# A change to a kernel

A Trainium2 kernel in raw Bass for eight cores. Each change is traced through the code before it is run; then its result is given, and at the end why.

## The inputs

From the reference program:

~~~python
kernel_name = 'mk_seq_preln_d1_jaxref_2048_1e8b78'
def setup_inputs(seed: int = 0):
    np.random.seed(seed)
    _w = jnp.asarray
    def _L0_attn_setup():
        import jax, jax.numpy as jnp
        import numpy as np
        B, S, D, H, DK, DL, DR = (2, 2048, 2048, 16, 128, 512, 64)
        EPS = 1e-06
        def _rmsnorm(x, w):
            return x * jax.lax.rsqrt(jnp.mean(x * x, axis=-1, keepdims=True) + EPS) * w
        def _rope_tables(seq_len, d):
            quarter = d // 4
            freq = (1.0 / 10000.0) ** jnp.linspace(0.0, 1.0, quarter, dtype=jnp.float32)
            freq = jnp.concatenate([freq, jnp.zeros((quarter,), jnp.float32)])
            theta = jnp.arange(seq_len, dtype=jnp.float32)[:, None] * freq[None, :]
            return (jnp.cos(theta), jnp.sin(theta))
        def _apply_rope(x, cos, sin):
            half = x.shape[-1] // 2
            x1, x2 = (x[..., :half], x[..., half:])
            c = cos[None, None, :, :]
            s = sin[None, None, :, :]
            y1 = x1 * c + x2 * s
            y2 = -x1 * s + x2 * c
            return jnp.concatenate([y1, y2], axis=-1)
        key = jax.random.key(seed)
        ks = jax.random.split(key, 9)
        w = lambda k, sh: jax.random.normal(k, sh, jnp.float32) * 0.02
        return {'x': jax.random.normal(ks[0], (B, S, D), jnp.float32), 'wq': w(ks[1], (D, H * DK)), 'w_kv_down': w(ks[2], (D, DL)), 'w_k_rope': w(ks[3], (DL, H * DR)), 'w_k_nope': w(ks[4], (DL, H * (DK - DR))), 'wv': w(ks[5], (DL, H * DK)), 'wo': w(ks[6], (H * DK, D)), 'q_norm_w': jnp.ones((DK,), jnp.float32), 'k_norm_w': jnp.ones((DK,), jnp.float32)}
    _L0_attn_in = _L0_attn_setup()
    def _L0_ffn_setup():
        import jax, jax.numpy as jnp
        import numpy as np
        D_MODEL = 2048
        D_FF = 8192
        BATCH = 4
        SEQ = 2048
        MAX_EXP = 4
        NUM_BITS = 8
        C_CHUNKS = 2
        SCALE = 0.1
        def _pow2_ternary(key, out_dim, in_dim, max_exp):
            k1, k2 = jax.random.split(key)
            t = jax.random.randint(k1, (out_dim, in_dim), -1, 2).astype(jnp.float32)
            e = jax.random.randint(k2, (out_dim, in_dim), 0, max_exp + 1).astype(jnp.float32)
            return t * jnp.exp2(-e)
        def _lookup_act(h):
            total_bits = NUM_BITS * C_CHUNKS
            qmax = 2 ** (total_bits - 1) - 1
            qmin = -2 ** (total_bits - 1)
            q = jnp.clip(jnp.round(h / SCALE), qmin, qmax)
            return jax.nn.gelu(q * SCALE)
        key = jax.random.key(seed)
        kx, k1, k2 = jax.random.split(key, 3)
        x = jax.random.normal(kx, (BATCH, SEQ, D_MODEL), dtype=jnp.float32)
        W1 = _pow2_ternary(k1, D_FF, D_MODEL, MAX_EXP)
        W2 = _pow2_ternary(k2, D_MODEL, D_FF, MAX_EXP)
        return {'x': x, 'W1': W1, 'W2': W2}
    _L0_ffn_in = _L0_ffn_setup()
    _d = {
        "L0_attn_x": _L0_attn_in["x"],
        "L0_attn_wq": _L0_attn_in["wq"],
        "L0_attn_w_kv_down": _L0_attn_in["w_kv_down"],
        "L0_attn_w_k_rope": _L0_attn_in["w_k_rope"],
        "L0_attn_w_k_nope": _L0_attn_in["w_k_nope"],
        "L0_attn_wv": _L0_attn_in["wv"],
        "L0_attn_wo": _L0_attn_in["wo"],
        "L0_attn_q_norm_w": _L0_attn_in["q_norm_w"],
        "L0_attn_k_norm_w": _L0_attn_in["k_norm_w"],
        "L0_ffn_W1": _L0_ffn_in["W1"],
        "L0_ffn_W2": _L0_ffn_in["W2"],
    }
    _x0 = _d["L0_attn_x"]
    _d["L0_attn_x"] = jax.random.normal(jax.random.fold_in(jax.random.key(seed), 1), (8, 2048, 2048), dtype=_x0.dtype)
    del _x0
    return _d
~~~

## The kernel

This version passes the check below. Parts that the changes do not touch are left out, as marked.

~~~python
import contextlib
import numpy as np
import concourse.bass as bass
import concourse.mybir as mybir
from concourse.alu_op_type import AluOpType as OP
from concourse.bass_utils import run_bass_kernel_spmd
F32 = mybir.dt.float32
BF16 = mybir.dt.bfloat16
AF = mybir.ActivationFunctionType
AX = mybir.AxisListType.X
S, D, H, DK, DL, DFF = 2048, 2048, 16, 128, 512, 8192
M32 = float(np.float32(1.5 * 2 ** 23))
M64 = float(1.5 * 2 ** 52)
PI_LO = float(np.nextafter(np.float32(np.pi), np.float32(0.0)))
INV_2PI = float(np.float32(1.0 / (2.0 * np.pi)))
C2PI_HI = 6.28125
C2PI_LO = float(2.0 * np.pi - 6.28125)
EXP_ROOM = 75.0
LAST = 639
PERM = list(range(0, 16)) + list(range(32, 48)) + list(range(16, 32)) + list(range(48, 128))
FREQ = [float(f) for f in
        np.float32(1.0 / 10000.0) ** np.linspace(0.0, 1.0, 16, dtype=np.float32)]
BASE = 16512
# ... lines 24 to 26 left out
MISC = R34 + 65536
def steps():
    out = []
    for g in range(4):
        for qb in range(4):
            for hh in range(4):
                for kt in range(4 * qb + 4):
                    out.append((g, qb, hh, kt))
    return out
STEPS = steps()
UNIT_END = [n for n, (g, qb, hh, kt) in enumerate(STEPS) if kt == 4 * qb + 3]
def unit_of(n):
    g, qb, hh, kt = STEPS[n]
    return g * 16 + qb * 4 + hh
def diag_of(n):
    g, qb, hh, kt = STEPS[n]
    return kt - 4 * qb
DIAG_UPTO = [sum(1 for m in range(n + 1) if diag_of(m) >= 0) for n in range(640)]
def kb_of(i):
    if i < 6:
        return (-26, -22, -18, -14, -6, -2)[i]
    if i < 8:
        return 4 + 5 * (i - 6)
    if i < 16:
        return 15 + 8 * (i - 8)
    return 80 + 9 * (i - 16)
KB = {kb_of(i): i for i in range(64)}
K_SQ, K_V, K_RED, K_RS = 1, 2, 3, 4
def k_norm(i):
    return kb_of(i) + (6 if i < 6 else 8)
def k_tr(i):
    return kb_of(i) + (8 if i < 6 else 11)
NORM_AT = {k_norm(i): i for i in range(64)}
IT0 = -28
QKV0 = 57
def its_of(n):
    return range(IT0 + 4 * (n - QKV0), IT0 + 4 * (n - QKV0) + 4)
TSEQ = sorted([(k_tr(i), 0, i) for i in range(64)] +
              [(UNIT_END[u] + 6, 1, u) for u in range(64)])
TIDX = {(kind, i): e for e, (it, kind, i) in enumerate(TSEQ)}
TAT = {}
for _e, (_it, _kind, _i) in enumerate(TSEQ):
    TAT.setdefault(_it, []).append((_kind, _i))
QSEQ = [(r // 8, 8 * hf + r % 8) for hf in range(2) for r in range(16)] + \
       [(g, tc) for g in (2, 3) for tc in range(16)]
QEND = [max(n for n in range(64) if QSEQ[n][0] == g) for g in range(4)]
TILES = []
# ... lines 74 to 77 left out
TPOS = {x: m for m, x in enumerate(TILES)}
QBANK = [(0, 1, 4, 5)[TPOS["q", n] % 4] for n in range(64)]
LBANK = [(0, 1, 4, 5)[TPOS["l", i] % 4] for i in range(16)]
LN_TR = {m: m + 2 for m in range(6)} | {9 + 2 * k: 8 + k for k in range(8)}
LN_PREP = {m: m + 3 for m in range(5)} | {6 + 2 * k: 8 + k for k in range(8)}
NPRE, NRING = 4, 12
def w_index(tb, part, k):
    return tb * 128 + part * 64 + k
def a_pos(fc):
    if fc < 16:
        return 32 + fc
    if fc < 48:
        return fc - 16
    return fc
def build_nc():
    nc = bass.Bass("TRN2", target_bir_lowering=False)
    def din(name, shape):
        return nc.dram_tensor(name, shape, F32, kind="ExternalInput").ap()
    x_h = din("x", [S, D])
    wkv_h = din("wkvp", [128, 16, 512])
    wq_h = din("wqp", [4, 128, 16, 512])
    wk_h = din("wkp", [128, 4, 2048])
    wv_h = din("wvp", [128, 4, 2048])
# ... lines 101 to 106 left out
    kwr_h = din("kwr", [1, DK])
    out_h = nc.dram_tensor("out", [S, D], F32, kind="ExternalOutput").ap()
    w1b_h = nc.dram_tensor("w1b", [64, 128, 2048], BF16, kind="Internal").ap()
    w2b_h = nc.dram_tensor("w2b", [64, 128, 2048], BF16, kind="Internal").ap()
    x2_h = nc.dram_tensor("x2s", [S, D], F32, kind="Internal").ap()
    def sb(name, shape, dt, off):
        return nc.alloc_sbuf_tensor_at(name, [128] + shape, dt, offset=off).ap()
    qT = sb("qT", [16, 2048], BF16, R2)
    xa = [sb(f"xa{i}", [2048], F32, R2 + 32768 + 8192 * i) for i in range(3)]
    lna = [sb(f"lna{i}", [2048], BF16, R2 + 57344 + 4096 * i) for i in range(2)]
    tb_pos = sb("tb_pos", [16], F32, R2)
    tb_fr = sb("tb_fr", [16], F32, R2 + 64)
    tb_ang = sb("tb_ang", [16, 16], F32, R2 + 1024)
    tb_u = sb("tb_u", [256], F32, R2 + 2048)
    tb_a = sb("tb_a", [256], F32, R2 + 3072)
    tb_b = sb("tb_b", [256], F32, R2 + 4096)
    tb_k = sb("tb_k", [256], F32, R2 + 5120)
    tb_r = sb("tb_r", [256], F32, R2 + 6144)
    tb_s = sb("tb_s", [256], F32, R2 + 7168)
    tb_h = sb("tb_h", [256], F32, R2 + 8192)
    tb_one = sb("tb_one", [4], F32, R2 + 9216)
    ln1T = sb("ln1T", [16, 16, 128], BF16, R1)
    kT = [sb("kT0", [4, 2048], BF16, R1), sb("kT1", [4, 2048], BF16, R1 + 32896)]
    vt = [sb("v0", [16, 4, 129], BF16, R1 + 16384), sb("v1", [16, 4, 129], BF16, R1 + 49280)]
    xd = [sb(f"xd{i}", [2048], F32, R1 + 8192 * i) for i in range(3)]
    lnd = [sb(f"lnd{i}", [2048], BF16, R1 + 24576 + 4096 * i) for i in range(2)]
    act = sb("act", [64, 512], BF16, R1)
    wpre = [sb(f"wpre{i}", [2048], BF16, R1 + 49152 + 4096 * i) for i in range(NPRE)]
    latT = sb("latT", [4, 2048], BF16, R34)
    wkv = sb("wkv", [16, 512], BF16, R34 + 16384)
    wk = sb("wk", [4, 2048], BF16, R34 + 16384)
    wq = [sb("wq0", [16, 512], BF16, R34 + 32768), sb("wq1", [16, 512], BF16, R34 + 49152)]
    wv = sb("wv", [4, 2048], BF16, R34 + 32768)
    wo = [sb("wo0", [16, 512], BF16, R34 + 49152)] + \
         [sb(f"wo{i}", [16, 512], BF16, R34 + 16384 * (i - 1)) for i in range(1, 4)]
    wr = [sb(f"wr{i}", [2048], BF16, R34 + 4096 * i) for i in range(NRING)]
    xr = [sb(f"xr{i}", [512], F32, R34 + 49152 + 2048 * i) for i in range(8)]
    ident = sb("ident", [128], BF16, MISC)
    tri = sb("tri", [128], BF16, MISC + 256)
    ck = sb("ck", [16, 16], F32, MISC + 512)
    sk = sb("sk", [16, 16], F32, MISC + 1536)
    Z = MISC + 2560
    cq = sb("cq", [16, 2, 16], F32, Z)
    sq = sb("sq", [16, 2, 16], F32, Z + 2048)
    pt = [sb(f"pt{i}", [512], BF16, Z + 1024 * i) for i in range(4)]
    qn = [sb(f"qn{i}", [4, 128], BF16, Z + 4096 + 1024 * i) for i in range(2)]
    avt = [sb(f"avt{i}", [4, 128], BF16, Z + 4096 + 1024 * i) for i in range(2)]
    rt1 = sb("rt1", [4, 2, 16], F32, Z + 6144)
    rt2 = sb("rt2", [4, 2, 16], F32, Z + 6656)
    ktoka = [sb(f"ktoka{i}", [4, 128], BF16, Z + 7168 + 1024 * i) for i in range(2)]
    ktokb = [sb(f"ktokb{i}", [4, 128], BF16, R34 + 49152 + 1024 * i) for i in range(4)]
    ktok = [ktoka[i % 2] if i < 6 else ktokb[i % 4] for i in range(64)]
    KFREE = [None if i < 2 or 6 <= i < 10 else i - 2 if i < 6 else i - 4 for i in range(64)]
    ksq = sb("ksq", [4, 128], F32, Z + 9216)
    t1 = [sb(f"t1{i}", [512], F32, Z + 2048 * i) for i in range(2)]
    t2 = [sb(f"t2{i}", [512], F32, Z + 4096 + 2048 * i) for i in range(2)]
    V0 = Z + 11264
    sqj = sb("sqj", [4, 128], BF16, V0 + 1056)
    bn = [sb(f"bn{i}", [4, 6], F32, V0 + 0 + 96 * i) for i in range(2)]
    mv = [sb(f"mv{i}", [2], F32, V0 + 192 + 32 * i) for i in range(2)]
    sd = [sb(f"sd{i}", [1], F32, V0 + 256 + 32 * i) for i in range(2)]
    rr = [sb(f"rr{i}", [1], F32, V0 + 320 + 32 * i) for i in range(2)]
    nm = [sb(f"nm{i}", [1], F32, V0 + 384 + 32 * i) for i in range(2)]
    qss = [sb(f"qss{i}", [4], F32, V0 + 448 + 32 * i) for i in range(2)]
    qsd = [sb(f"qsd{i}", [4], F32, V0 + 512 + 32 * i) for i in range(2)]
    qr = [sb(f"qr{i}", [4], F32, V0 + 576 + 32 * i) for i in range(2)]
    kss = [sb(f"kss{i}", [4], F32, V0 + 640 + 32 * i) for i in range(2)]
    krs = [sb(f"krs{i}", [4], F32, V0 + 704 + 32 * i) for i in range(2)]
    rl = sb("rl", [4], F32, V0 + 768)
    kwc = sb("kwc", [1], F32, V0 + 800)
    qwc = sb("qwc", [1], F32, V0 + 832)
    nb = sb("nb", [1], F32, V0 + 864)
    eps1 = sb("eps1", [1], F32, V0 + 896)
    eps2 = sb("eps2", [1], F32, V0 + 928)
    epsq = sb("epsq", [1], F32, V0 + 960)
    half = sb("half", [4], F32, V0 + 992)
    kms = sb("kms", [4], F32, V0 + 1024)
    qwb = sb("qwb", [128], F32, Z + 7168)
    kwb = sb("kwb", [128], F32, Z + 7680)
    qkm = sb("qkm", [2], F32, Z + 8192)
    bnd = sb("bnd", [1], F32, Z + 8224)
    def view(ap, off, dims):
        return bass.AP(ap.tensor, ap.offset + off, [[ap.ap[0][0], 128]] + dims)
    with contextlib.ExitStack() as stk:
        bank = [stk.enter_context(nc.psum_tensor(f"b{i}", [128, 512], F32))[:, :]
                for i in range(8)]
        bankh = [b.bitcast(BF16) for b in bank]
        def sem(name):
            return stk.enter_context(nc.semaphore(name))
        def sems(name, n):
            return [stk.enter_context(nc.semaphore(f"{name}{i}")) for i in range(n)]
        d_sm = sem("d_sm")
        d_xa = sems("d_xa", 3)
        d_kv = sem("d_kv")
        d_wq = sems("d_wq", 4)
        d_wk = sem("d_wk")
        d_wv = sem("d_wv")
        d_wo = sems("d_wo", 4)
        d_c = sems("d_c", 16)
        d_xd = sems("d_xd", 3)
        d_xs = sems("d_xs", 3)
        d_w = sems("d_w", NRING)
        d_wp = sems("d_wp", NPRE)
        d_xr = sems("d_xr", 8)
        d_o = sems("d_o", 8)
        s_fill = sem("s_fill")
        s_cst = sem("s_cst")
        s_ang = sem("s_ang")
        s_sin = sem("s_sin")
        s_bnd = sem("s_bnd")
        s_bsq = sem("s_bsq")
        s_nb = sem("s_nb")
        s_ones = sem("s_ones")
        s_st = sem("s_st")
        s_sd = sem("s_sd")
        s_rn = sem("s_rn")
        s_ln = sem("s_ln")
        s_lT = sem("s_lT")
        s_lE = sem("s_lE")
        s_lF = sem("s_lF")
        s_m2 = sem("s_m2")
        s_r2 = sem("s_r2")
        s_n2 = sem("s_n2")
        s_a2 = sem("s_a2")
        s_T2 = sem("s_T2")
        s_E2 = sem("s_E2")
        s_lat = sem("s_lat")
        s_latE = sem("s_latE")
        s_Q = sem("s_Q")
        s_qss = sem("s_qss")
        s_qsd = sem("s_qsd")
        s_qn = sem("s_qn")
        s_qro = sem("s_qro")
        s_qT = sem("s_qT")
        s_qE = sem("s_qE")
        s_K = sem("s_K")
        s_V = sem("s_V")
        s_kc = sem("s_kc")
        s_ksq = sem("s_ksq")
        s_kred = sem("s_kred")
        s_kms = sem("s_kms")
        s_krs = sem("s_krs")
        s_kro = sem("s_kro")
        s_vE = sem("s_vE")
        s_T = sem("s_T")
        s_TE = sem("s_TE")
        s_S = sem("s_S")
        s_exp = sem("s_exp")
        s_msk = sem("s_msk")
        s_av = sem("s_av")
        s_avE = sem("s_avE")
        s_wo = sem("s_wo")
        s_woE = sem("s_woE")
        s_w = sem("s_w")
        s_f1a = sem("s_f1a")
        s_f1b = sem("s_f1b")
        s_gel = sem("s_gel")
        s_f2 = sem("s_f2")
        s_f2E = sem("s_f2E")
        def sync_prog(sy):
            sy.dma_start(out=qwb, in_=bass.AP(qwr_h.tensor, 0, [[0, 128], [1, 128]])
                         ).then_inc(d_sm, 16)
            sy.dma_start(out=xa[0], in_=x_h[0:128, :]).then_inc(d_xa[0], 16)
            for c in range(1, 16):
                if c >= 3:
                    sy.wait_ge(s_ln, c - 2)
                sy.dma_start(out=xa[c % 3], in_=x_h[c * 128:(c + 1) * 128, :]
                             ).then_inc(d_xa[c % 3], 16)
            sy.wait_ge(s_av, 480)
            for c in range(3):
                sy.dma_start(out=xd[c], in_=x_h[c * 128:(c + 1) * 128, :]).then_inc(d_xd[c], 16)
            sy.wait_ge(d_c[0], 128)
            sy.wait_ge(s_av, 640)
            for w in range(NPRE):
                sy.dma_start(out=wpre[w], in_=w1b_h[w]).then_inc(d_wp[w], 16)
            for c in range(16):
                sy.wait_ge(s_woE, 4 * c + 4)
                sy.dma_start(out=x2_h[c * 128:(c + 1) * 128, :], in_=xd[c % 3]
                             ).then_inc(d_xs[c % 3], 16)
                if c + 3 < 16:
                    sy.wait_ge(s_a2, c + 1)
                    sy.wait_ge(d_xs[c % 3], 16 * (c // 3 + 1))
                    sy.dma_start(out=xd[c % 3], in_=x_h[(c + 3) * 128:(c + 4) * 128, :]
                                 ).then_inc(d_xd[c % 3], 16)
            for c in range(3):
                sy.wait_ge(d_xs[c], 16 * len(range(c, 16, 3)))
            sy.wait_ge(s_wo, 64)
            for w in range(NPRE, 512):
                tb, part, k = w // 128, w % 128 // 64, w % 64
                r = w - NPRE
                if tb == 0 and k % 8 == 0:
                    sy.wait_ge(d_c[part * 8 + k // 8], 128)
                if r >= NRING:
                    sy.wait_ge(s_w, w - NRING + 1)
                if part == 1 and k % 16 == 4:
                    dq = k // 16
                    for tcl in range(4):
                        m = (tb * 4 + dq) * 4 + tcl
                        if m >= 8:
                            sy.wait_ge(d_o[m % 8], 16 * (m // 8))
                        row = (tb * 4 + tcl) * 128
                        sy.dma_start(out=xr[m % 8],
                                     in_=x2_h[row:row + 128, dq * 512:(dq + 1) * 512]
                                     ).then_inc(d_xr[m % 8], 16)
                src = (w1b_h if part == 0 else w2b_h)[k]
                sy.dma_start(out=wr[r % NRING], in_=src).then_inc(d_w[r % NRING], 16)
            for i in range(8):
                sy.wait_ge(d_o[i], 16 * 8)
        def gpsimd_prog(g):
            def load_cast(out, in_, sm):
                g.dma_start(out=out, in_=in_, max_dma_last_dim=8192).then_inc(sm, 16)
            def cast_batch(b):
                if b >= 3:
                    g.wait_ge(d_c[b - 3], 128)
                src, dst, k0 = (w1_h, w1b_h, 8 * b) if b < 8 else (w2_h, w2b_h, 8 * (b - 8))
                for k in range(k0, k0 + 8):
                    g.dma_start(out=dst[k], in_=src[k]).then_inc(d_c[b], 16)
            def load_halves(out, in_, sm):
                for p in range(2):
                    load_cast(out[:, 8 * p:8 * p + 8, :], in_[:, 8 * p:8 * p + 8, :], sm)
            load_halves(wq[0], wq_h[0], d_wq[0])
            g.iota(tb_pos, pattern=[[128, 16]], base=0, channel_multiplier=1,
                   allow_small_or_imprecise_dtypes=True)
            for f in range(16):
                g.memset(tb_fr[:, f:f + 1], FREQ[f])
            g.memset(tb_one, 1.0)
            g.memset(eps1, 1e-5)
            g.memset(eps2, 1e-7)
            g.memset(epsq, 1e-6)
            g.memset(half, -0.5)
            g.memset(ident, 1.0)
            g.memset(tri, 1.0).then_inc(s_fill, 1)
            g.wait_ge(s_fill, 1)
            g.affine_select(ident, ident, pattern=[[-1, 128]], compare_op=OP.is_equal, fill=0.0,
                            base=0, channel_multiplier=1)
            g.affine_select(tri, tri, pattern=[[1, 128]], compare_op=OP.is_ge, fill=0.0,
                            base=0, channel_multiplier=-1).then_inc(s_cst, 1)
            g.wait_ge(d_sm, 64)
            g.memset(qwc[0:32, :], 1.0).then_inc(s_cst, 1)
            g.wait_ge(d_wq[0], 32)
            load_halves(wkv, wkv_h, d_kv)
            g.wait_ge(d_kv, 32)
            load_halves(wq[1], wq_h[1], d_wq[1])
            g.wait_ge(s_ln, 16)
            cast_batch(0)
            g.wait_ge(s_Q, 19)
            cast_batch(1)
            g.wait_ge(s_Q, QEND[0] + 1)
            load_halves(wq[0], wq_h[2], d_wq[2])
            g.wait_ge(s_lat, 16)
            load_cast(wk, wk_h, d_wk)
            g.wait_ge(s_Q, QEND[1] + 1)
            load_halves(wq[1], wq_h[3], d_wq[3])
            g.wait_ge(s_Q, 34)
            cast_batch(2)
            g.wait_ge(s_Q, 40)
            cast_batch(3)
            g.wait_ge(s_Q, QEND[2] + 1)
            load_cast(wv, wv_h, d_wv)
            g.wait_ge(s_Q, 53)
            cast_batch(4)
            g.wait_ge(s_Q, 57)
            g.memset(vt[0][:, :, :, 128:129], 1.0).then_inc(s_ones, 1)
            def key_part(it):
                if it - K_SQ in KB:
                    i = KB[it - K_SQ]
                    g.wait_ge(s_kc, i + 1)
                    if i >= 1:
                        g.wait_ge(s_kred, i)
                    g.tensor_tensor(ksq, ktok[i], ktok[i], OP.mult).then_inc(s_ksq, 1)
                if it - K_RS in KB:
                    i = KB[it - K_RS]
                    g.wait_ge(s_kred, i + 1)
                    g.tensor_scalar(kms, kss[i % 2], 128.0 * 1e-6, None, OP.add).then_inc(s_kms, 1)
                    g.wait_ge(s_kms, i + 1)
                    g.tensor_tensor(krs[i % 2], kms, half, OP.pow).then_inc(s_krs, 1)
            for it in range(IT0, 0):
                key_part(it)
            g.wait_ge(s_Q, 64)
            g.memset(vt[1][:, :, :, 128:129], 1.0).then_inc(s_ones, 1)
            for it in range(0, 643):
                key_part(it)
                if it % 43 == 20 and 5 + it // 43 < 16:
                    cast_batch(5 + it // 43)
                if it == 518:
                    g.wait_ge(s_T, TIDX[0, 63] + 1)
                    g.wait_ge(s_V, 64)
                    for q in range(4):
                        load_cast(wo[q], wo_h[q], d_wo[q])
        def rope(v, buf, ct, st, tc):
            xv = view(buf, 0, [[128, 4], [16, 2], [1, 16]])
            v.tensor_tensor(rt1, xv, ct, OP.mult)
            v.tensor_tensor(rt2, xv, st, OP.mult)
            v.drain()
            v.tensor_tensor(buf[:, :, 0:16], rt1[:, :, 0, :], rt2[:, :, 1, :], OP.add)
            return v.tensor_tensor(buf[:, :, 16:32], rt1[:, :, 1, :], rt2[:, :, 0, :], OP.subtract)
        def vector_prog(v):
            v.wait_ge(s_cst, 1)
            v.tensor_scalar(tb_one[:, 1:2], tb_one[:, 0:1], M64, -M64, OP.add, OP.add)
            v.tensor_tensor(tb_ang, view(tb_pos, 0, [[1, 16], [0, 16]]),
                            view(tb_fr, 0, [[0, 16], [1, 16]]), OP.mult)
            v.drain()
            ang = view(tb_ang, 0, [[1, 256]])
            v.tensor_scalar(tb_one[:, 2:3], tb_one[:, 1:2], -1.0, 1.0, OP.mult, OP.add)
            v.tensor_scalar(tb_u, ang, INV_2PI, None, OP.mult)
            v.drain()
            v.tensor_scalar(tb_a, tb_u, M32, -M32, OP.add, OP.add)
            v.tensor_scalar(tb_b, tb_u, M64, -M64, OP.add, OP.add)
            v.drain()
            v.scalar_tensor_tensor(tb_k, tb_a, tb_one[:, 2:3], tb_b, OP.mult, OP.add)
            v.drain()
            v.scalar_tensor_tensor(tb_a, tb_k, -C2PI_HI, ang, OP.mult, OP.add)
            v.drain()
            v.scalar_tensor_tensor(tb_b, tb_k, -C2PI_LO, tb_a, OP.mult, OP.add)
            v.drain()
            v.tensor_scalar(tb_r, tb_b, PI_LO, -PI_LO, OP.min, OP.max).then_inc(s_ang, 1)
            def stats(c):
                v.wait_ge(d_xa[c % 3], 16 * (c // 3 + 1))
                for j in range(4):
                    v.bn_stats(bn[c % 2][:, j, :], xa[c % 3][:, 512 * j:512 * j + 512])
                v.drain()
                v.bn_aggr(mv[c % 2], bn[c % 2]).then_inc(s_st, 1)
            def factors(c):
                v.wait_ge(s_sd, c + 1)
                v.reciprocal(rr[c % 2], sd[c % 2])
                v.drain()
                v.scalar_tensor_tensor(nm[c % 2], mv[c % 2][:, 0:1], -1.0, rr[c % 2],
                                       OP.mult, OP.mult).then_inc(s_rn, 1)
            def ln_copy(c):
                v.wait_ge(s_lT, 2 * c + 1)
                v.tensor_copy(view(ln1T, c * 2048, [[1, 1024]]), bankh[6]).then_inc(s_lE, 1)
            stats(0)
            stats(1)
            factors(0)
            stats(2)
# ... lines 442 to 456 left out
            def bound_squared():
                v.tensor_tensor(qwb, qwb, qwb, OP.mult)
                v.tensor_tensor(kwb, kwb, kwb, OP.mult)
                v.drain()
                v.tensor_reduce(qkm[:, 0:1], qwb, axis=AX, op=OP.max)
                v.tensor_reduce(qkm[:, 1:2], kwb, axis=AX, op=OP.max)
                v.drain()
                v.tensor_tensor(bnd, qkm[:, 0:1], qkm[:, 1:2], OP.mult).then_inc(s_bnd, 1)
            def exp_bias():
                v.wait_ge(s_bsq, 1)
                v.tensor_scalar(nb, nb, -1.0, EXP_ROOM, OP.mult, OP.add)
                v.drain()
                v.tensor_scalar(nb, nb, 0.0, None, OP.min).then_inc(s_nb, 1)
            def q_post(n):
                g, tc = QSEQ[n]
                v.wait_ge(s_qsd, n + 1)
                v.reciprocal(qr[n % 2], qsd[n % 2])
                v.drain()
                if n >= 2:
                    v.wait_ge(s_qT, n - 1)
                v.tensor_tensor(qn[n % 2], view(bank[QBANK[n]], 0, [[128, 4], [1, 128]]),
                                view(qr[n % 2], 0, [[1, 4], [0, 128]]), OP.mult).then_inc(s_qn, 1)
                v.drain()
                rope(v, qn[n % 2], view(cq, tc * 32, [[0, 4], [16, 2], [1, 16]]),
                     view(sq, tc * 32, [[0, 4], [16, 2], [1, 16]]), tc).then_inc(s_qro, 1)
            def q_copy(n):
                g, tc = QSEQ[n]
                v.wait_ge(s_qT, n + 1)
                v.tensor_scalar(qT[:, 4 * g:4 * g + 4, tc * 128:(tc + 1) * 128],
                                view(bankh[2 + n % 2], 0, [[128, 4], [1, 128]]), qwc, None,
                                OP.mult).then_inc(s_qE, 1)
            def key_part(it):
                if it - K_RED in KB:
                    i = KB[it - K_RED]
                    g, kt = i // 16, i % 16
                    if g >= 2 and kt == 0:
                        v.wait_ge(s_av, 160 * (g - 1))
                    v.wait_ge(s_V, i + 1)
# ... lines 495 to 511 left out
            def key_copy(i):
                g, kt = i // 16, i % 16
                v.wait_ge(s_T, TIDX[0, i] + 1)
                v.tensor_scalar(kT[g % 2][:, :, kt * 128:(kt + 1) * 128],
                                view(bankh[7], 0, [[128, 4], [1, 128]]), kwc, None,
                                OP.mult).then_inc(s_TE, 1)
            def out_copy(u):
                g, qb, hh = u // 16, u // 4 % 4, u % 4
                v.wait_ge(s_T, TIDX[1, u] + 1)
                v.tensor_copy(qT[:, 4 * g + hh, qb * 512:(qb + 1) * 512], bankh[7][:, 0:512]
                              ).then_inc(s_TE, 1)
            def key_steps(its):
                for it in its:
                    key_part(it)
                    for kind, i in TAT.get(it, []):
                        key_copy(i)
# ... lines 528 to 548 left out
            def av_out(u):
                b = 2 + 2 * (u % 2)
                if u >= 2:
                    v.wait_ge(s_T, TIDX[1, u - 2] + 1)
                else:
                    v.wait_ge(s_qT, 64)
                v.wait_ge(s_av, UNIT_END[u] + 1)
# ... lines 556 to 563 left out
            for it in range(0, 644):
                if it < 2:
                    q_copy(62 + it)
                if 1 <= it <= 640 and diag_of(it - 1) >= 0:
                    n = it - 1
                    c0 = 128 * diag_of(n)
# ... lines 570 to 575 left out
                for kind, i in TAT.get(it, []):
                    if kind == 0:
                        key_copy(i)
                    else:
                        out_copy(i)
            def factors2(c):
                v.wait_ge(s_r2, c + 1)
                v.reciprocal(rr[c % 2], sd[c % 2])
                v.drain()
                v.scalar_tensor_tensor(nm[c % 2], mv[c % 2][:, 0:1], -1.0, rr[c % 2],
                                       OP.mult, OP.mult).then_inc(s_n2, 1)
            def ln_copy2(c):
                for p in range(2):
                    v.wait_ge(s_T2, 2 * c + p + 1)
                    v.tensor_copy(qT[:, 8 * p:8 * p + 8, c * 128:(c + 1) * 128],
                                  view(bankh[6 + p], 0, [[128, 8], [1, 128]])).then_inc(s_E2, 1)
            for c in range(16):
# ... lines 593 to 602 left out
                if c == 0:
                    out_copy(63)
                else:
                    ln_copy2(c - 1)
                factors2(c)
            def f1_out(tb, fc):
                k = tb * 64 + fc
                v.wait_ge(s_w, w_index(tb, 0, fc) + 1)
                v.tensor_scalar(t1[k % 2], bank[4 * (tb % 2) + fc % 4], M32, -M32, OP.add, OP.add
                                ).then_inc(s_f1a, 1)
                v.drain()
                if k >= 2:
                    v.wait_ge(s_gel, k - 1)
                v.tensor_scalar(t2[k % 2], t1[k % 2], 32767.0, -32768.0, OP.min, OP.max
                                ).then_inc(s_f1b, 1)
            for tb in range(4):
                for fc in range(64):
                    f1_out(tb, fc)
                    if tb == 0 and fc == 3:
                        ln_copy2(15)
                for dq in range(4):
                    b0 = (4 - 4 * (tb % 2)) if dq % 2 == 0 else 4 * (tb % 2)
                    for tcl in range(4):
                        m = (tb * 4 + dq) * 4 + tcl
                        if tcl < 3:
                            v.wait_ge(s_f2, 3 * (tb * 4 + dq) + tcl + 1)
                        else:
                            v.wait_ge(s_w, w_index(tb, 1, dq * 16 + 15) + 1)
                        v.wait_ge(d_xr[m % 8], 16 * (m // 8 + 1))
                        v.tensor_tensor(xr[m % 8], bank[b0 + tcl], xr[m % 8], OP.add
                                        ).then_inc(s_f2E, 1)
        def scalar_prog(s):
# ... lines 635 to 641 left out
            def root(c):
                s.wait_ge(s_st, c + 1)
                s.activation(sd[c % 2], mv[c % 2][:, 1:2], AF.Sqrt, bias=eps1).then_inc(s_sd, 1)
            def apply(c):
                s.wait_ge(s_rn, c + 1)
                if c >= 2:
                    s.wait_ge(s_lT, 2 * (c - 2) + 2)
                s.activation(lna[c % 2], xa[c % 3], AF.Identity, scale=rr[c % 2], bias=nm[c % 2]
                             ).then_inc(s_ln, 1)
            def ln_copy(c):
                s.wait_ge(s_lT, 2 * c + 2)
                s.activation(view(ln1T, c * 2048 + 1024, [[1, 1024]]), bankh[7], AF.Copy
                             ).then_inc(s_lF, 1)
# ... lines 655 to 662 left out
            def key_part(it):
                if it in KB:
                    i = KB[it]
                    s.wait_ge(s_K, i + 1)
                    if KFREE[i] is not None:
                        s.wait_ge(s_T, TIDX[0, KFREE[i]] + 1)
                    s.activation(view(ktok[i], 0, [[1, 512]]), bank[6], AF.Copy
                                 ).then_inc(s_kc, 1)
            def latent_copy(i):
                tb, dl = i // 4, i % 4
                s.wait_ge(s_lat, i + 1)
                s.activation(latT[:, dl, tb * 512:tb * 512 + 512], bank[LBANK[i]], AF.Copy
                             ).then_inc(s_latE, 1)
            def q_root(n):
                s.wait_ge(s_Q, n + 1)
                if n >= 2:
                    s.wait_ge(s_qn, n - 1)
                for hh in range(4):
                    a = s.activation(sqj[:, hh, :], bank[QBANK[n]][:, hh * 128:(hh + 1) * 128],
                                     AF.Square, accum_out=qss[n % 2][:, hh:hh + 1])
                a.then_inc(s_qss, 1)
                s.wait_ge(s_qss, n + 1)
                s.activation(qsd[n % 2], qss[n % 2], AF.Sqrt, scale=1.0 / 128.0, bias=epsq
                             ).then_inc(s_qsd, 1)
            for m, (kind, n) in enumerate(TILES):
                if m in LN_PREP:
                    root(LN_PREP[m])
                if kind == "l":
                    latent_copy(n)
                else:
                    if n == 33:
                        s.wait_ge(s_bnd, 1)
                        s.activation(nb, bnd, AF.Sqrt, scale=128.0).then_inc(s_bsq, 1)
                    if n >= QKV0:
                        key_part(its_of(n)[0])
                        key_part(its_of(n)[1])
                    q_root(n)
                if m in LN_PREP:
                    apply(LN_PREP[m])
                if m in LN_TR:
                    ln_copy(LN_TR[m])
                if kind == "q" and n >= QKV0:
                    key_part(its_of(n)[2])
                    key_part(its_of(n)[3])
            s.wait_ge(s_nb, 1)
            s.wait_ge(s_qro, 64)
            for it in range(0, 643):
                if it <= LAST:
                    c0 = 128 * max(diag_of(it), 0)
                    s.wait_ge(s_S, it + 1)
                    s.activation(pt[it % 4][:, c0:512], bank[it % 2][:, c0:512], AF.Exp, bias=nb
                                 ).then_inc(s_exp, 1)
                key_part(it)
            for c in range(16):
                s.wait_ge(s_m2, c + 1)
                s.activation(sd[c % 2], mv[c % 2][:, 1:2], AF.Sqrt, scale=0.01, bias=eps2
                             ).then_inc(s_r2, 1)
                s.wait_ge(s_n2, c + 1)
                if c >= 2:
                    s.wait_ge(s_T2, 2 * (c - 2) + 2)
                s.activation(lnd[c % 2], xd[c % 3], AF.Identity, scale=rr[c % 2], bias=nm[c % 2]
                             ).then_inc(s_a2, 1)
            for tb in range(4):
                for fc in range(64):
                    s.wait_ge(s_f1b, tb * 64 + fc + 1)
                    s.activation(act[:, a_pos(fc), :], t2[fc % 2], AF.Gelu_apprx_tanh, scale=0.1
                                 ).then_inc(s_gel, 1)
                for dq in range(4):
                    for tcl in range(4):
                        m = (tb * 4 + dq) * 4 + tcl
                        row = (tb * 4 + tcl) * 128
                        s.wait_ge(s_f2E, m + 1)
                        s.dma_start(out=out_h[row:row + 128, dq * 512:(dq + 1) * 512],
                                    in_=xr[m % 8]).then_inc(d_o[m % 8], 16)
        def tensor_prog(t):
            def ln_t(c):
                t.wait_ge(s_ln, c + 1)
                for p in range(2):
                    if c >= 1:
                        t.wait_ge(s_lE if p == 0 else s_lF, c)
                    for i in range(8):
                        dc = 8 * p + i
                        tr = t.transpose(bankh[6 + p][:, i * 128:(i + 1) * 128],
                                         lna[c % 2][:, dc * 128:(dc + 1) * 128], ident)
                    tr.then_inc(s_lT, 1)
            def bank_free(m):
                if m >= 4:
                    kind, k = TILES[m - 4]
                    if kind == "q":
                        t.wait_ge(s_qn, k + 1)
                    else:
                        t.wait_ge(s_latE, k + 1)
            def latent(tb, dl):
                i = tb * 4 + dl
                bank_free(TPOS["l", i])
                for dc in range(16):
                    mm = t.matmul(bank[LBANK[i]], wkv[:, dc, dl * 128:(dl + 1) * 128],
                                  ln1T[:, 4 * tb:4 * tb + 4, dc, :],
                                  start=(dc == 0), stop=(dc == 15))
                mm.then_inc(s_lat, 1)
            def q_mm(n, part=range(16)):
                g, tc = QSEQ[n]
                if tc == 0:
                    t.wait_ge(d_wq[g], 32)
                if g == 0:
                    t.wait_ge(s_lE, tc + 1)
                    t.wait_ge(s_lF, tc + 1)
                bank_free(TPOS["q", n])
                for dc in part:
                    mm = t.matmul(bank[QBANK[n]], ln1T[:, tc, dc, :], wq[g % 2][:, dc, :],
                                  start=(dc == 0), stop=(dc == 15))
                if part[-1] == 15:
                    mm.then_inc(s_Q, 1)
            def q_t(n):
                t.wait_ge(s_qro, n + 1)
                if n >= 2:
                    t.wait_ge(s_qE, n - 1)
                for hh in range(4):
                    tr = t.transpose(bankh[2 + n % 2][:, hh * 128:(hh + 1) * 128],
                                     qn[n % 2][:, hh, :], ident)
                tr.then_inc(s_qT, 1)
            def key_part(it):
                if it in KB:
                    i = KB[it]
                    if i == 0:
                        t.wait_ge(d_wk, 16)
                        t.wait_ge(s_latE, 16)
                        t.wait_ge(s_lE, 16)
                        t.wait_ge(s_lF, 16)
                    else:
                        t.wait_ge(s_vE, i)
                    g, kt = i // 16, i % 16
                    for dl in range(4):
                        mm = t.matmul(bank[6], latT[:, dl, kt * 128:(kt + 1) * 128],
                                      wk[:, dl, g * 512:(g + 1) * 512],
                                      start=(dl == 0), stop=(dl == 3))
                    mm.then_inc(s_K, 1)
                if it - K_V in KB:
                    i = KB[it - K_V]
                    if i == 0:
                        t.wait_ge(d_wv, 16)
                    t.wait_ge(s_kc, i + 1)
                    g, kt = i // 16, i % 16
                    for dl in range(4):
                        mm = t.matmul(bank[6], latT[:, dl, kt * 128:(kt + 1) * 128],
                                      wv[:, dl, g * 512:(g + 1) * 512],
                                      start=(dl == 0), stop=(dl == 3))
                    mm.then_inc(s_V, 1)
            def key_t(i):
                e = TIDX[0, i]
                if e >= 1:
                    t.wait_ge(s_TE, e)
                t.wait_ge(s_kro, i + 1)
                for hh in range(4):
                    tr = t.transpose(bankh[7][:, hh * 128:(hh + 1) * 128], ktok[i][:, hh, :],
                                     ident)
                tr.then_inc(s_T, 1)
            def out_t(u):
                t.wait_ge(s_TE, TIDX[1, u])
                t.wait_ge(s_avE, 2 * u + 2)
                for qc in range(4):
                    tr = t.transpose(bankh[7][:, qc * 128:(qc + 1) * 128], avt[u % 2][:, qc, :],
                                     ident)
                tr.then_inc(s_T, 1)
            def key_steps(its):
                for it in its:
                    key_part(it)
                    for kind, i in TAT.get(it, []):
                        key_t(i)
            t.wait_ge(s_cst, 1)
            for c in range(2):
                ln_t(c)
            for m, (kind, n) in enumerate(TILES):
                if kind == "l":
                    if n == 0:
                        t.wait_ge(d_kv, 32)
                    latent(n // 4, n % 4)
                elif n < QKV0:
                    q_mm(n)
                else:
                    q_mm(n, range(0, 8))
                    key_steps(its_of(n)[0:2])
                    q_mm(n, range(8, 16))
                if m in LN_TR:
                    ln_t(LN_TR[m])
                if kind == "q" and n >= 2:
                    q_t(n - 2)
                if kind == "q" and n >= QKV0:
                    key_steps(its_of(n)[2:4])
            t.wait_ge(s_ones, 2)
            def score(n):
                g, qb, hh, kt = STEPS[n]
                c0 = 128 * max(diag_of(n), 0)
                if hh == 0 and kt >= 4 * qb:
                    t.wait_ge(s_TE, TIDX[0, 16 * g + kt] + 1)
                if n >= 2:
                    t.wait_ge(s_exp, n - 1)
                else:
                    t.wait_ge(s_qn, 61 + n)
                if n == 480:
                    t.wait_ge(s_qE, 64)
                t.matmul(bank[n % 2][:, c0:512], kT[g % 2][:, hh, kt * 128:(kt + 1) * 128],
                         qT[:, 4 * g + hh, qb * 512 + c0:(qb + 1) * 512],
                         start=True, stop=True).then_inc(s_S, 1)
            def weigh(n):
                g, qb, hh, kt = STEPS[n]
                u, j = unit_of(n), diag_of(n)
                b = 2 + 2 * (u % 2)
                if kt == 0 and u >= 2:
                    t.wait_ge(s_avE, 2 * (u - 2) + 2)
                elif kt == 0:
                    t.wait_ge(s_qE, 64)
                if hh == 0 and kt >= 4 * qb:
                    t.wait_ge(s_vE, 16 * g + kt + 1)
                if j >= 0:
                    t.wait_ge(s_msk, DIAG_UPTO[n])
                else:
                    t.wait_ge(s_exp, n + 1)
                for qc in range(max(j, 0), 4):
                    mm = t.matmul(bank[b + qc // 2][:, (qc % 2) * 129:(qc % 2) * 129 + 129],
                                  pt[n % 4][:, qc * 128:(qc + 1) * 128], vt[g % 2][:, kt, hh, :],
                                  start=(kt == 0 and qc % 2 == 0), stop=(j == qc and qc % 2 == 1))
                mm.then_inc(s_av, 1)
            for it in range(0, 644):
# ... lines 887 to 891 left out
                for kind, i in TAT.get(it, []):
                    if kind == 0:
                        key_t(i)
                    else:
                        out_t(i)
                if 0 <= it - 3 <= LAST:
                    weigh(it - 3)
            def wo_mm(c, dq):
                wi = 4 * c + dq
                if c == 0:
                    t.wait_ge(d_wo[dq], 16)
                if wi == 2:
                    t.wait_ge(s_avE, 2 * 62 + 2)
                if wi >= 4:
                    t.wait_ge(s_woE, wi - 3)
                for h in range(16):
                    mm = t.matmul(bank[wi % 4], qT[:, h, c * 128:(c + 1) * 128], wo[dq][:, h, :],
                                  start=(h == 0), stop=(h == 15))
                mm.then_inc(s_wo, 1)
            def ln_t2(c):
                t.wait_ge(s_a2, c + 1)
                if c == 0:
                    t.wait_ge(s_vE, 64)
                for p in range(2):
                    if c >= 1:
                        t.wait_ge(s_E2, 2 * (c - 1) + p + 1)
                    for i in range(8):
                        dc = 8 * p + i
                        tr = t.transpose(bankh[6 + p][:, i * 128:(i + 1) * 128],
                                         lnd[c % 2][:, dc * 128:(dc + 1) * 128], ident)
                    tr.then_inc(s_T2, 1)
            for c in range(16):
# ... lines 924 to 927 left out
                if c == 0:
                    out_t(63)
                else:
                    ln_t2(c - 1)
            def wait_weight(w):
                if w < NPRE:
                    t.wait_ge(d_wp[w], 16)
                    return wpre[w]
                r = w - NPRE
                t.wait_ge(d_w[r % NRING], 16 * (r // NRING + 1))
                return wr[r % NRING]
            def f1_mm(tb, fc):
                w = w_index(tb, 0, fc)
                wt = wait_weight(w)
                if fc == 0:
                    t.wait_ge(s_E2, 8 if tb == 0 else 32)
                if fc >= 4:
                    t.wait_ge(s_f1a, tb * 64 + fc - 3)
                elif tb == 0:
                    t.wait_ge(s_woE, 61 + fc)
                else:
                    t.wait_ge(s_f2E, ((tb - 1) * 4 + 2) * 4 + fc + 1)
                for dc in range(16):
                    mm = t.matmul(bank[4 * (tb % 2) + fc % 4], wt[:, dc * 128:(dc + 1) * 128],
                                  qT[:, dc, tb * 512:(tb + 1) * 512],
                                  start=(dc == 0), stop=(dc == 15))
                mm.then_inc(s_w, 1)
            def f2_bank_free(tb, dq, tcl):
                if dq == 0:
                    if tb == 0:
                        t.wait_ge(s_E2, 32)
                    else:
                        t.wait_ge(s_f2E, ((tb - 1) * 4 + 3) * 4 + tcl + 1)
                elif dq == 1:
                    t.wait_ge(s_f1a, tb * 64 + 61 + tcl)
                else:
                    t.wait_ge(s_f2E, (tb * 4 + dq - 2) * 4 + tcl + 1)
            def f2_mm(tb, dq, fq):
                w = w_index(tb, 1, dq * 16 + fq)
                wt = wait_weight(w)
                b0 = (4 - 4 * (tb % 2)) if dq % 2 == 0 else 4 * (tb % 2)
                def one(fs, tcl):
                    fc = fq * 4 + fs
                    if fc == 0:
                        f2_bank_free(tb, dq, tcl)
                    if dq == 0 and tcl == 0:
                        t.wait_ge(s_gel, tb * 64 + fc + 1)
                    col = a_pos(fc)
                    return t.matmul(bank[b0 + tcl], act[:, col, tcl * 128:(tcl + 1) * 128],
                                    wt[:, fs * 512:(fs + 1) * 512],
                                    start=(fc == 0), stop=(fc == 63))
                if fq < 15:
                    for fs in range(4):
                        for tcl in range(4):
                            mm = one(fs, tcl)
                else:
                    for tcl in range(4):
                        for fs in range(4):
# ... lines 986 to 989 left out
            for tb in range(4):
                for fc in range(64):
                    f1_mm(tb, fc)
                    if tb == 0 and fc == 3:
                        ln_t2(15)
                for dq in range(4):
# ... lines 996 to 1004 left out
_NC_CACHE = None
def kernel(L0_attn_x, L0_attn_wq, L0_attn_w_kv_down, L0_attn_w_k_rope,
# ... lines 1007 to 1010 left out
    x = np.asarray(L0_attn_x, dtype=f32)
    wq = np.asarray(L0_attn_wq, dtype=f32).reshape(D, H, DK)[:, :, PERM].reshape(D, H * DK)
    wkv = np.asarray(L0_attn_w_kv_down, dtype=f32)
    wkr = np.asarray(L0_attn_w_k_rope, dtype=f32).reshape(DL, H, 64)
# ... lines 1015 to 1023 left out
    shared = dict(
        wkvp=c(wkv.reshape(16, 128, 512).transpose(1, 0, 2)),
        wqp=c(wq.reshape(16, 128, 4, 512).transpose(2, 1, 0, 3)),
        wkp=c(wk.reshape(4, 128, 2048).transpose(1, 0, 2)),
        wvp=c(wv.reshape(4, 128, 2048).transpose(1, 0, 2)),
# ... lines 1029 to 1033 left out
    if _NC_CACHE is None:
        _NC_CACHE = build_nc()
# ... lines 1036 to 1040 left out
~~~

## The check

Each version is built for the chip and then run in the instruction-level simulator with its race detector on. The run must end, and the outputs must be finite and agree with the reference within bounds. A version can fail by a data race, a semaphore race, a deadlock, NaN or inf, wrong values, a read of memory that it has not written, or a refusal by the build. The simulator fills memory that was never written with NaN and refuses most reads of bytes that still belong to an earlier tile.

## Change 1, to the kernel above

~~~diff
--- before.py
+++ after.py
@@ -268,7 +268,9 @@
                          ).then_inc(d_sm, 16)
             sy.dma_start(out=xa[0], in_=x_h[0:128, :]).then_inc(d_xa[0], 16)
             for c in range(1, 16):
-                if c >= 3:
+                if c < 3:
+                    sy.wait_ge(d_wq[0], 16 * c)
+                else:
                     sy.wait_ge(s_ln, c - 2)
                 sy.dma_start(out=xa[c % 3], in_=x_h[c * 128:(c + 1) * 128, :]
                              ).then_inc(d_xa[c % 3], 16)
@@ -343,7 +345,7 @@
                             base=0, channel_multiplier=-1).then_inc(s_cst, 1)
             g.wait_ge(d_sm, 64)
             g.memset(qwc[0:32, :], 1.0).then_inc(s_cst, 1)
-            g.wait_ge(d_wq[0], 32)
+            g.wait_ge(s_ln, 4)
             load_halves(wkv, wkv_h, d_kv)
             g.wait_ge(d_kv, 32)
             load_halves(wq[1], wq_h[1], d_wq[1])
~~~

### Trace

1. Hunk 1, `sync_prog`: before the loads of xa[1] and xa[2], where nothing was waited on, it adds `sy.wait_ge(d_wq[0], 16 * c)`, values 16 and 32; c >= 3 keeps `s_ln`. Hunk 2, `gpsimd_prog`: before `load_halves(wkv, wkv_h, d_kv)`, `g.wait_ge(d_wq[0], 32)` becomes `g.wait_ge(s_ln, 4)`. Touched: d_wq[0], s_ln, xa[1], xa[2], wkv. No tile, bank or shape changes.

2. Who increments d_wq[0]? `load_halves(wq[0], wq_h[0], d_wq[0])` is the first gpsimd call. Its loop runs p = 0, 1 and issues two DMAs, `out[:, 0:8, :]` and `out[:, 8:16, :]`, each `.then_inc(sm, 16)`. Between them stands no wait. The total is 32, both DMAs are in flight together, and both are cast loads on the GpSimd queue. The semaphore d_wq[2] is separate, so nothing else reaches d_wq[0].

3. Trip c = 1: sync waits for d_wq[0] >= 16. Which increments meet it? The author seems to read it as "first half landed". The Trainium skill's DMA page says that a DMA's 16 is sixteen +1 writes from engines that finish independently, and that with two DMAs in flight on one semaphore a wait for an intermediate multiple can be passed by a mix of both. It also says that DMAs on the same queue are not ordered in completion. So 16 can be 16+0, 0+16 or, say, 10+6. This is a wait that different increments can meet.

4. Does data depend on that wait? The DMA behind it writes xa[1] from x_h, which has nothing to do with wq[0]. xa[1] is first written here, so no earlier reader needs protection. The numbers would therefore be unaffected. The ambiguity of the wait itself remains, because the pair of increments is not ordered with a wait at 16.

5. Trip c = 2: the wait is for 32, the full sum of both DMAs, which only one state meets. This one is sound. Trips c = 3 to 15: `s_ln, c - 2`, unchanged; c = 3 waits for 1 and c = 15 for 13.

6. Do other printed waits have the shape of step 3? `d_kv` is waited on at 32 of 32, `d_wq[g]` at 32 of 32, `d_c[...]` at 128 of 8 x 16, and `d_wo[dq]` at 16 with one DMA each. In `d_xa[c % 3]` the next load is issued only after s_ln has shown the earlier one consumed. Every printed multi-DMA wait is on the full total; the new 16 is the only partial one.

7. Hunk 2: can s_ln reach 4 without wkv? s_ln 4 is apply(3). LN_PREP has m = 0 mapped to 3, so apply(3) follows the work of TILES[0] in the scalar loop. If that tile is a query tile, q_root(0) needs s_Q 1, which needs d_wq[0] 32 and the first transposes, not wkv. The lines that fill TILES are left out, so the order is not certain; LN_TR, feeding chunk m + 2 after tile m for m < 6, fits query tiles first. apply(3) also waits on `s_lT` 4, given by ln_t(1) before the tile loop, and xa[0] for chunk 3 waits on s_ln 1. No printed cycle appears.

8. Does the lost d_wq[0] wait uncover anything? s_ln 4 follows apply(2), which reads xa[2], whose load was issued after d_wq[0] >= 32. So the wkv load still follows both halves of wq[0]. wkv lies at R34 + 16384 and wq[0] at R34 + 32768; they do not overlap (16 x 512 x 2 = 16384 bytes). Tensor still waits on d_kv at 32 before latent 0. That closes.

9. Can sync stall? d_wq[0] is fed by gpsimd's first instructions, which wait on nothing, so 16 and 32 are reached. The d_sm wait comes later in gpsimd and does not block them.

10. Forecast: the deadlock and data-order questions close on the printed lines. What stands is the wait of sync at 16 on a semaphore that two unordered DMAs raise, and it is met on every schedule at the start of the kernel. A race detector over semaphores should reject it, although the values would come out right.

Verdict before the run: it fails with a semaphore race (chance of passing: 11 in 100).

### Result

The version failed with a semaphore race.

~~~text
SemaphoreRace: SP (I-171) waits for semaphore $105 d_wq0 >= 16, which can be met by Pool (I-1435) (incremented it to 16) and also by Pool (I-1436) (incremented it to 32): on hardware the wait may pass after either.
~~~

## Trying a fix

Step 3 found it: SP's I-171 is the c = 1 wait, and Pool's I-1435 and I-1436 are the two halves of wq[0] that raise d_wq0 to 16 and 32. The threshold must be the total, which keeps both x loads behind the weights.

~~~diff
--- before.py
+++ after.py
@@ -270,5 +270,5 @@
             for c in range(1, 16):
                 if c < 3:
-                    sy.wait_ge(d_wq[0], 16 * c)
+                    sy.wait_ge(d_wq[0], 32)
                 else:
                     sy.wait_ge(s_ln, c - 2)
~~~

Both trips now wait for 32, which needs all of both DMAs, so no uncounted increment is left. GpSimd issues the halves before any wait, so xa[1] cannot stall. The changed wait at s_ln 4 remains: it needs apply(3), which likely follows a query tile that needs wq[0] and not wkv. A different order in the left-out TILES lines could deadlock there, which is the main remaining risk. Chance of passing: 93 in 100.

The patched version passed the check.

The run confirms that the full-total wait clears the race and, with hunk 2's `g.wait_ge(s_ln, 4)` kept, that nothing deadlocks in the simulator; the patched version was not run on a chip. The patch cures the fault but gives up the staggering: xa[1] no longer goes after the first half alone, and the c = 2 wait adds nothing. "The threshold must be the total" is too strong: issuing the second half only after a wait for the first would also make 16 unambiguous. The TILES order was a guess, marked likely.

## Why change 1 failed

A wait for at least a count is sound when each increment that it does not count is ordered after the wait, or after the increments that it does count. The second half of wq[0] was ordered after neither. The message shows this rule at work, and the Trainium skill's DMA page supports it: two DMAs in flight on one semaphore can fill a partial count together. Before the change, the printed waits on d_wq[0] all asked for 32.

On a chip the wait would be just as loose, but it guards only the issue time of the first write of xa[1], which no reader precedes and whose reader waits on d_xa. By the code, only the checker objects (not run on a chip).

The trace in hindsight. The forecast was right. Step 3 decided it, and step 4 correctly kept data out of it.

Step 6 ends too widely with "Every printed multi-DMA wait is on the full total": d_w[r % NRING], for one, is waited on at running counts, `16 * (r // NRING + 1)`. Those are unambiguous because each next load on that semaphore first waits on s_w for the earlier one to be consumed. Step 7 holds: for apply(3) the line `2 * (c - 2) + 2` gives 4, which ln_t(1) supplies.

Step 7 rested in part on the left-out TILES lines. The patched version keeps hunk 2's `g.wait_ge(s_ln, 4)` and finishes in the simulator, which settles the deadlock doubt there.

To carry over. When a wait is added on a semaphore that several unordered DMAs raise, check that its value is the full total; for a partial count, give the DMA meant a semaphore of its own, or order every increment that the wait does not count after the wait or after the increments that it counts. The same queue does not give that order; a wait before the later DMA is issued does.
